# A change to a kernel

A Trainium2 kernel in raw Bass. Each change is traced through the code before it is run; then its result is given, and at the end why.

## The inputs

The reference program's inputs, by name, type and shape:

~~~text
x: float32 [128, 64, 128]
ctx_1024: float32 [128, 64, 128]
mask_1x1xSxS2_if1: int32 [1, 1, 64, 64]
mask_BxS2_if1: int32 [128, 64]
g_xattn: float32 [4]
g_ffn: float32 [4]
L0_xattn_Wq: float32 [128, 128]
L0_xattn_Wk: float32 [128, 128]
L0_xattn_Wv: float32 [128, 128]
L0_xattn_Wp: float32 [128, 128]
L0_xattn_bp: float32 [128]
L0_ffn_ln_gamma: float32 [128]
L0_ffn_ln_beta: float32 [128]
L0_ffn_router_w: float32 [8, 128]
L0_ffn_gate_up_w: float32 [8, 768, 128]
L0_ffn_down_w: float32 [8, 128, 384]
L0_ffn_shared_gate_up_w: float32 [256, 128]
L0_ffn_shared_down_w: float32 [128, 128]
L1_xattn_Wq: float32 [128, 128]
L1_xattn_bq: float32 [128]
L1_xattn_Wk: float32 [128, 128]
L1_xattn_bk: float32 [128]
L1_xattn_Wv: float32 [128, 128]
L1_xattn_bv: float32 [128]
L1_xattn_Wo: float32 [128, 128]
L1_xattn_bo: float32 [128]
L1_ffn_gate_w: float32 [8, 128]
L1_ffn_gate_b: float32 [8]
L1_ffn_rms_w: float32 [8]
L1_ffn_w1: float32 [8, 128, 256]
L1_ffn_b1: float32 [8, 256]
L1_ffn_w2: float32 [8, 256, 128]
L1_ffn_b2: float32 [8, 128]
L2_xattn_w_q: float32 [128, 128]
L2_xattn_w_k: float32 [128, 128]
L2_xattn_w_v: float32 [128, 128]
L2_xattn_w_o: float32 [128, 128]
L2_ffn_weight: float32 [128, 128]
L2_ffn_bias: float32 [128]
L3_xattn_Wq: float32 [16, 128, 8]
L3_xattn_bq: float32 [16, 8]
L3_xattn_Wk: float32 [16, 128, 8]
L3_xattn_bk: float32 [16, 8]
L3_xattn_Wv: float32 [16, 128, 8]
L3_xattn_bv: float32 [16, 8]
L3_xattn_Wo: float32 [128, 128]
L3_xattn_bo: float32 [128]
L3_ffn_router_w: float32 [8, 128]
L3_ffn_w1: float32 [8, 512, 128]
L3_ffn_b1: float32 [8, 512]
L3_ffn_w2: float32 [8, 128, 512]
L3_ffn_b2: float32 [8, 128]
~~~

## The kernel

This version passes the check below. Parts that the changes do not touch are left out, as marked.

~~~python
from contextlib import ExitStack
import numpy as np
import concourse.bass as bass
from concourse import mybir
F32 = mybir.dt.float32
F16 = mybir.dt.float16
BF16 = mybir.dt.bfloat16
F8 = mybir.dt.float8e4
I32 = mybir.dt.int32
ALU = mybir.AluOpType
ACT = mybir.ActivationFunctionType
AX = mybir.AxisListType.X
P = 128
BATCH, SEQ, D = 128, 64, 128
H, DH = 16, 8
# ... lines 16 to 18 left out
CW = LT * P
CHUNKS = TILES // LT
# ... lines 21 to 51 left out
def program(nc, a, out):
    xg = nc.dram_tensor("xg", (XROWS, XW), F32, kind="Internal").ap()
    yg = nc.dram_tensor("yg", (YROWS, D), F32, kind="Internal").ap()
    rawd = nc.dram_tensor("rawd", (2, 2, P, CW), F32, kind="Internal").ap()
    with ExitStack() as ctx:
# ... lines 57 to 91 left out
        vsum = sb("vsum", [P, 2, CW])
# ... lines 93 to 183 left out
        raw_ok, raw_ld = map(sem, ("raw_ok", "raw_ld"))
        raw_st = [sem("raw_st0"), sem("raw_st1")]
# ... lines 186 to 214 left out
        def val(i, u, per, plus):
            return per * u + plus if i is None else i * (2 * per) + (per * u + plus)
# ... lines 217 to 219 left out
        def xs(i, u, t, n=1):
            if i is None:
                return x_sb[:, (u * LT + t) * D:(u * LT + t + n) * D]
            return x_sb[:, bass.ds(i * (2 * CW) + (u * LT + t) * D, n * D)]
        def ctx_count(lay, i, u):
            n = 16 * (lay * (10 - u % 2) + u // 2 + 1)
            return n if i is None else i * 16 + n
        def v_ready(e, lay, i, u):
            if lay == 0:
                e.wait_ge(v_ok, val(i, u, 1, 1))
            else:
                e.wait_ge(q_ev, val(i, u, QUSES[lay], qbase(lay) + 2))
        def qbase(lay):
            return NP * sum(QUSES[:lay]) + (lay + 1 if lay else 0)
        def ahead(u, s, by):
            return u + (s + by) // LT, (s + by) % LT
        def v3(ap, n):
            return ap.rearrange("p (a b) -> p a b", a=n)
        block = ctx.enter_context(nc.Block())
        @block.sync
        def _(sp):
            nconst = [0]
            def load(dst, src, s=const_in, **kw):
                sp.dma_start(dst, src, **kw).then_inc(s, 16)
                nconst[0] += s is const_in
            x_tiles = x_sb[:, 0:TILES * D].rearrange("p (t d) -> p t d", d=D)
            x_dram = a["x"].rearrange("(t p) d -> p t d", p=P)
            load(x_tiles[:, 0:LT, :], x_dram[:, 0:LT, :], x_in)
            for dst, name in ((ident, "ident"), (cosk, "cosk"), (sink, "sink"), (cosv, "cosv"), (sinv, "sinv"),
                              (vec, "vec"), (b1, "b1")):
                load(dst[:, :], a[name])
            load(rows[:, :, :], a["rows"])
            load(b2[:, :], a["b2"])
            load(rw[:, :, :], a["rw"])
            load(rbc[:, :, :], a["rbc"].broadcast_to([P, 4, E]))
            load(bias2[:, :], a["L2_bias"].broadcast_to([P, D]))
            load(wqs[:, 0, :], a["L2_w"])
            load(tri[:, :], a["tri"])
            load(tcon[:, :], a["tcon"].broadcast_to([P, 32 + NB + E * E]))
            load(tokc[:, :], a["tokc"])
            load(tg[:, :], a["gates"].broadcast_to([P, 8]))
            for b in range(2):
                load(m_int[b * SEQ:(b + 1) * SEQ, 0, 0, :], a["mask_qk"])
            assert nconst[0] == N_CONST
            sp.wait_ge(init, N_INIT)
            def attention(lay):
                load(w_att[:, 0:6 if lay == 0 else 4, :], a[f"watt{lay}"], watt_in)
                def load_ffn():
                    load(wsh if lay == 0 else w_ffn[:, 0:a["wffn1"].shape[1]], a[f"wffn{lay}"], wffn_in, max_dma_last_dim=8192)
                def ctx_load(i, u):
                    if i is None:
                        src = a["ctxT"][:, u * CW:(u + 1) * CW]
                        if u >= 2:
                            v_ready(sp, lay, i, u - 2)
                    else:
                        src = a["ctxT"][:, bass.ds(sp.snap(i * (2 * CW) + u * CW), CW)]
                        v_ready(sp, lay, i, u - 2)
                    sp.dma_start(ctxT[:, u % 2, :], src).then_inc(ctx_in[u % 2], 16)
                def spread_k(i, u):
                    b = u % 2
                    if lay == 0:
                        sp.wait_ge(kt_ok, val(i, u, 1, 1))
                    else:
# ... lines 283 to 288 stand in the diff
                    for b in range(2):
                        src = a["mask_bk"][:, b, at, :]
                        sp.dma_start(m_int[:, b, :, :], src.broadcast_to([P, LT, SEQ])).then_inc(mask_in, 16)
                def y_load(i, u):
                    m = MO[0]
                    if i is None:
                        src = yg[u * 2 * CW:(u + 1) * 2 * CW, :]
                        if u >= 2:
                            sp.wait_ge(m["c_ok"], u - 1)
                    else:
                        src = yg[bass.ds(sp.snap(i * (4 * CW) + u * 2 * CW), 2 * CW), :]
                        sp.wait_ge(m["c_ok"], val(i, u, 1, -1))
                    sp.dma_start(yin[u % 2], src.rearrange("(t p c) d -> p t c d", p=P, c=2)).then_inc(m[f"yi{u % 2}"], 16)
                if lay == 1:
                    y_load(None, 0)
                    y_load(None, 1)
                ctx_load(None, 0)
                ctx_load(None, 1)
                if lay == 0:
                    load(x_tiles[:, LT:, :], x_dram[:, LT:, :], x_rest)
                spread_k(None, 0)
                if lay == 2:
                    masks(None, 0)
                    masks(None, 1)
                ctx_load(None, 2)
                spread_k(None, 1)
# ... lines 315 to 320 stand in the diff
                    if lay == 2:
                        masks(i, u + 2)
                    spread_k(i, u + 2)
                if lay == 1:
                    y_load(None, 2)
                turn(None, 0)
                turn(None, 1)
                with sp.Fori(0, (CHUNKS - 6) // 2) as i:
                    turn(i, 2)
# ... lines 330 to 335 stand in the diff
                sp.wait_ge(ctx_in[0], 160 * (lay + 1))
                sp.wait_ge(ctx_in[1], 144 * (lay + 1))
            def experts(lay):
                m = MO[lay]
                sp.wait_ge(m["tab"], 1)
                for x in range(E):
                    row = sp.value_load(padrow[0:1, x:x + 1], min_val=0, max_val=XROWS - SLOT)
                    sp.dma_start(xg[bass.ds(row, SLOT), :], a["pads"][x * SLOT:(x + 1) * SLOT, :]).then_inc(pad_done, 16)
                sp.wait_ge(pad_done, 16 * E * (1 + lay // 3))
                for k in range(4):
                    sp.wait_ge(m[f"sd{k}"], 16 * 2 * GT * (NG // 4))
                def rows_in(j):
                    b = j % RBUF
                    if j >= RBUF:
                        sp.wait_ge(m["t_ps"], j - RBUF + 1)
                        sp.wait_ge(m["row"], 4 * (j - RBUF + 1))
                    row = sp.value_load(table[0:1, j, 0:1], min_val=0, max_val=XROWS - SLOT)
                    sp.dma_start(xin[:, b, :, :], xg[bass.ds(row, SLOT), :].rearrange("(t p) d -> p t d", p=P))                        .then_inc(m[f"xl{b}"], 16)
                for j in range(NB):
                    rows_in(j)
            def results_in():
                m = MO[3]
                for u in range(CHUNKS):
                    if u >= 4:
                        sp.wait_ge(m["c_ok"], u - 3)
                    sp.dma_start(yfin[u % 4], yg[u * 2 * CW:(u + 1) * 2 * CW, :].rearrange("(t p c) d -> p t c d", p=P, c=2))\
                        .then_inc(m[f"yi{u % 4}"], 16)
            attention(0)
            barrier(sp, 0)
            barrier(sp, 1)
            experts(0)
            barrier(sp, 2)
            attention(1)
            barrier(sp, 3)
            barrier(sp, 4)
            attention(2)
            barrier(sp, 5)
            attention(3)
            barrier(sp, 6)
            experts(3)
            barrier(sp, 7)
            results_in()
        @block.gpsimd
        def _(pool):
            e = pool
            for s in CREDITED:
                e.sem_inc(s, K0)
            n_init = [0]
            def fill(ap, v):
                e.memset(ap, v).then_inc(init, 1)
                n_init[0] += 1
            fill(x_sb[:, TILES * D:], 0.0)
            fill(mhalf[:, :], -0.5)
            fill(ones[:, :], 1.0)
# ... lines 390 to 436 left out
            def y_sum(i, u):
                m = MO[0]
                e.wait_ge(m[f"yi{u % 2}"], 16 * (u // 2 + 1) if i is None else i * 16 + 16 * (u // 2 + 1))
                e.tensor_tensor(yin[u % 2][:, :, 0, :], yin[u % 2][:, :, 0, :], yin[u % 2][:, :, 1, :], ALU.add)\
                    .then_inc(m["y2"], 1)
            def attention(lay):
# ... lines 443 to 454 left out
                def turn(i, u):
# ... lines 456 to 459 left out
                    if i is not None or u + 2 <= CHUNKS:
# ... lines 461 to 605 left out
        def _(act):
# ... lines 607 to 611 left out
            def xt(ph, i, u):
                n = val(i, u, 1, ph * NP + 1)
                e.wait_ge(xt_ps, n)
                if i is not None or u >= 2:
# ... lines 616 to 626 left out
            def k_out(lay, i, u):
                n0 = lay * NK
                if i is not None or u + n0 > 0:
                    e.wait_ge(kexp_in, val(i, u, 16 * H, 16 * H * n0))
                if i is not None or u >= 2:
                    e.wait_ge(s_ps, val(i, u - 1, LT, K0 + lay * NS))
                kw = {} if lay in (0, 2) else {"bias": vec[:, (1 if lay == 1 else 4):(2 if lay == 1 else 5)]}
                q_use(lay, i, u, 0, kT[:, :], **kw)
                if lay == 0:
                    if i is not None or u > 0:
                        e.wait_ge(v_ok, val(i, u, 1, 0))
                    q_use(lay, i, u, 1, kv_rot[:, :])
            def v_out(lay, i, u):
                if lay == 0:
                    if i is not None or u > 0:
                        e.wait_ge(v_ok, val(i, u, 1, 0))
                    q_use(lay, i, u, 2, v32[:, :])
                    e.wait_ge(kt_ok, val(i, u, 1, 1))
                    q_use(lay, i, u, 3, kv_rot[:, :])
                    return
                e.wait_ge(q_ps, val(i, u, 3, qbase(lay) + 2))
                if i is not None or u >= 2:
                    e.wait_ge(pv_ps, val(i, u - 1, LT, K0 + lay * TILES))
                for par in range(2):
                    rows_ = slice(64 * par, 64 * par + 64)
                    ins = e.activation(v2[rows_, u % 2, :, :].rearrange("p t (x y) -> p (t x) y", y=32)[:, :, DH * par:DH * par + DH],
                                       v3(psY[rows_, :], 64), ACT.Copy)
                ins.then_inc(q_ev, 1)
            def v_place(u):
                e.wait_ge(rope1, 5 * u + 5)
                if u >= 2:
                    e.wait_ge(pv_ps, val(None, u - 1, LT, K0))
                for par in range(2):
                    rows_ = slice(64 * par, 64 * par + 64)
                    m = e.activation(v2[rows_, u % 2, :, :].rearrange("p t (x y) -> p (t x) y", y=32)[:, :, DH * par:DH * par + DH],
                                     v3(v32[rows_, :], 64), ACT.Copy)
                m.then_inc(v_ok, 1)
            def q_out(lay, i, u):
                if i is not None or u >= 2:
                    e.wait_ge(s_ps, val(i, u - 1, LT, K0 + lay * NS))
                kw = {} if lay in (0, 2) else {"bias": vec[:, (8 if lay == 1 else 9):(9 if lay == 1 else 10)]}
                q_use(lay, i, u, QUSES[lay] - 1, qT[:, u % 2, :], scale=ATTN_SCALE, **kw)
            def exps(lay, i, u, s):
                e.wait_ge(s_sub, val(i, u, LT, K0 + lay * NS + s + 1))
                e.activation(sc[:, s % 2], sc[:, s % 2], ACT.Exp).then_inc(p_ok, 1)
            def p_high(lay, i, u, s):
                e.wait_ge(t_ps, val(i, u, LT, K0 + lay * NT + s + 1))
                e.wait_ge(pv_ps, val(i, u, LT, K0 + lay * TILES + s - 1))
                e.activation(pT[:, s % 2, :], psT[:, :], ACT.Copy).then_inc(pt_ok, 1)
            def heads_out(lay, i, u, h):
                e.wait_ge(pv_ps, val(i, u, LT, K0 + lay * TILES + 2 * h + 2))
                if h == 0 and (i is not None or u > 0 or lay > 0):
                    n = 16 * (lay * (CHUNKS // 2) + (u + 1) // 2)
                    e.wait_ge(raw_st[(u + 1) % 2], n if i is None else i * 16 + n)
                e.activation(raw[:, :, 2 * P * h:2 * P * h + 2 * P], psO[:, :].rearrange("p (a n) -> p a n", a=2), ACT.Copy)\
                    .then_inc(raw_ok, 1)
                if h == 1:
# ... lines 684 to 696 stand in the diff
                e.activation(rden[:, :], vsum[:, 1, :], ACT.Ln).then_inc(ln_d, 1)
                e.wait_ge(ln_d, val(i, u, 1, lay * CHUNKS + 1))
                e.activation(rden[:, :], rden[:, :], ACT.Exp, scale=-1.0).then_inc(rd_ok, 1)
            def bias_out(lay):
                if lay == 2:
                    return
                if lay != 0:
                    e.activation(kv_rot[:, 0:P], ident[:, :], ACT.Identity, bias=vec[:, (2 if lay == 1 else 5):(3 if lay == 1 else 6)],
                                 scale=0.0).then_inc(bv_ok, 1)
                e.wait_ge(gb_ps, lay - lay // 3 + 1)
                e.activation(gbo[:, :], psX[:, 0:D], ACT.Copy, scale=tg[:, lay:lay + 1]).then_inc(gb_ok, 1)
            def attention(lay):
                e.preload_act_table_set("natural_log_exp_and_others")
                bias_out(lay)
                k_out(lay, None, 0)
                v_out(lay, None, 0)
                xt(ATT[lay], None, 0)
                q_out(lay, None, 0)
                k_out(lay, None, 1)
                xt(ATT[lay], None, 1)
                exps(lay, None, 0, 0)
                exps(lay, None, 0, 1)
                p_high(lay, None, 0, 0)
                def turn(i, u):
                    for s in range(LT):
                        if s == 1:
                            q_out(lay, i, u + 1)
                        if s == 3 and (i is not None or u + 2 <= CHUNKS):
                            xt(ATT[lay], i, u + 2)
                        if s == 2 and (i is not None or u > 0):
                            inverse(lay, i, u - 1)
                        p_high(lay, i, *ahead(u, s, 1))
# ... lines 729 to 737 stand in the diff
                turn(None, 0)
                turn(None, 1)
                with e.Fori(0, (CHUNKS - 4) // 2) as i:
                    turn(i, 2)
# ... lines 742 to 748 stand in the diff
                    e.wait_ge(FQ["q8"], val(i, u, 1, -2))
                    if u >= 4:
                        e.wait_ge(FQ["y_ps"], val(i, u, 1, -3))
                    e.sem_inc(s_go, 1)
                    e.activation(xq16[:, :], xq8[:, :], ACT.Copy).then_inc(FQ["q16"], 1)
                def y_out(i, u):
                    e.wait_ge(FQ["y_ps"], val(i, u, 1, -2))
                    if u >= 4:
                        e.wait_ge(FQ["x"], val(i, u, 1, -3))
                    e.activation(y16[:, :], psQ[:, :], ACT.Copy).then_inc(FQ["y16"], 1)
                e.preload_act_table_set("natural_log_exp_and_others")
                k_out(lay, None, 0)
                v_out(lay, None, 0)
                xt(ATT[lay], None, 0)
                q_out(lay, None, 0)
                k_out(lay, None, 1)
                xt(ATT[lay], None, 1)
                exps(lay, None, 0, 0)
                exps(lay, None, 0, 1)
                p_high(lay, None, 0, 0)
                def turn(i, u):
                    inside = u < CHUNKS
                    quantised = 3 <= u < CHUNKS + 3
                    for s in range(LT):
                        if s == 1 and inside:
                            q_out(lay, i, u + 1)
                        if s == 3 and u + 2 <= CHUNKS:
                            xt(ATT[lay], i, u + 2)
                        if s == 2 and 0 < u <= CHUNKS:
                            inverse(lay, i, u - 1)
                        if inside:
                            p_high(lay, i, *ahead(u, s, 1))
# ... lines 781 to 789 stand in the diff
                        if s % 2 == 1 and inside:
                            heads_out(lay, i, u, s // 2)
                    if quantised:
                        y_out(i, u)
                for u in range(4):
                    turn(None, u)
                with e.Fori(0, (CHUNKS - 6) // 2) as i:
                    turn(i, 4)
                    turn(i, 5)
                for u in range(CHUNKS - 2, CHUNKS + 3):
                    turn(None, u)
            def attention_routed(lay):
                m = MO[lay]
                def turned(c):
                    e.wait_ge(m["xt_ps"], c + 1)
                    if c >= 1:
                        e.wait_ge(m["r_ps"], c)
                    if lay == 0:
                        e.activation(xTd[lay][:, :], psX[:, :], ACT.Identity, bias=vec[:, 7:8], scale=vec[:, 6:7])\
                            .then_inc(m["xt_sb"], 1)
                    else:
                        e.activation(xTd[lay][:, :], psX[:, :], ACT.Copy).then_inc(m["xt_sb"], 1)
                def logits_out(c):
                    e.wait_ge(m["r_ps"], c + 1)
                    if c >= 2:
                        e.wait_ge(m["seq"], MSTEPS[lay] * (c // 2 - 1) + 2)
                    b = c % 2 * LT * E
                    e.activation(lgt[:, b:b + LT * E], psX[:, 0:LT * E], ACT.Copy).then_inc(m["lg"], 1)
                def expo(g):
                    e.wait_ge(m["seq"], MSTEPS[lay] * g + 2)
                    e.activation(mlg[:, 1, :], mlg[:, 0, :], ACT.Exp).then_inc(m["exp"], 1)
                def expo2(g):
                    e.wait_ge(m["seq"], MSTEPS[lay] * g + 13)
                    e.activation(mcol[:, 6, :], mcol[:, 5, :], ACT.Exp).then_inc(m["exp"], 1)
                def rank_out(g):
                    e.wait_ge(m["rank_ps"], g + 1)
                    if g >= 1:
                        e.wait_ge(m["seq"], MSTEPS[lay] * (g - 1) + 21)
                    e.activation(rnk[:, :], psX[:, GT * E:2 * GT * E], ACT.Copy).then_inc(m["rk"], 1)
                e.preload_act_table_set("natural_log_exp_and_others")
                bias_out(lay)
                k_out(lay, None, 0)
                v_out(lay, None, 0)
                xt(ATT[lay], None, 0)
                q_out(lay, None, 0)
                if lay == 0:
                    v_place(0)
                k_out(lay, None, 1)
                xt(ATT[lay], None, 1)
                exps(lay, None, 0, 0)
                exps(lay, None, 0, 1)
                p_high(lay, None, 0, 0)
                for u in range(CHUNKS + 4):
                    inside = u < CHUNKS
                    c = u - 3
                    for s in range(LT):
                        if s == 0 and u >= 5 and u % 2 == 1:
                            expo((u - 5) // 2)
                        if s == 1 and inside:
                            q_out(lay, None, u + 1)
                        if s == 3 and u >= 5 and u % 2 == 1:
                            rank_out((u - 5) // 2)
                            if lay == 0:
                                expo2((u - 5) // 2)
                        if s == 3 and u + 2 <= CHUNKS:
                            xt(ATT[lay], None, u + 2)
                        if s == 2 and 0 < u <= CHUNKS:
                            inverse(lay, None, u - 1)
                        if inside:
                            p_high(lay, None, *ahead(u, s, 1))
# ... lines 860 to 875 stand in the diff
                f = FF[1]
                e.wait_ge(f["r_seq"], val(i, u, RSTEPS[1], REXP[1][0]))
                e.activation(rt[:, 4, :], rt[:, 3, :], ACT.Exp, scale=2.0 * float(np.sqrt(E))).then_inc(f["r_exp"], 1)
            def feed_forward(lay):
                if lay == 2:
                    return
                ph = FFP[lay]
                f, nb = FF[lay], sum(GROUPS[lay])
                def block_act(i, u, hb):
                    n = u * nb + hb
                    e.wait_ge(f["up_ps"], val(i, u, nb, K0 + hb + 1))
                    e.wait_ge(f["dn_ps"], val(i, u, nb, K0 + hb - 3))
                    e.activation(hbuf[:, n % 4, :], psU[n % 4], ACT.Gelu, bias=b1[:, hb:hb + 1]).then_inc(f["act_ok"], 1)
                e.wait_ge(b2_ps, 1)
                e.activation(gbo[:, :], psY[:, 0:D], ACT.Copy).then_inc(b2_ok, 1)
                xt(ph, None, 0)
                route_exp(None, 0)
                with e.Fori(0, CHUNKS // 2) as i:
                    for u in range(2):
                        for hb in range(nb):
                            block_act(i, u, hb)
                            if hb == 4:
                                xt(ph, i, u + 1)
                            if hb == 10:
                                route_exp(i, u + 1)
            def shared_expert():
                def xt_in(c):
                    e.wait_ge(sh_t, CHUNKS + c + 1)
                    if c >= 2:
                        e.wait_ge(su_ps, c - 1)
                    e.activation(xT[:, c % 2, :], psX[:, :], ACT.Identity, bias=vec[:, 7:8], scale=vec[:, 6:7]).then_inc(sh_xt, 1)
                def silu(c):
                    e.wait_ge(su_ps, c + 1)
                    if c >= 2:
                        e.wait_ge(su_h, c - 1)
                    e.activation(sg[:, c % 2, :], psU[2 * (c % 2)], ACT.Silu).then_inc(su_act, 1)
                xt_in(0)
                xt_in(1)
                for c in range(CHUNKS):
                    silu(c)
                    if c + 2 < CHUNKS:
                        xt_in(c + 2)
            def experts(lay):
                m, n = MO[lay], HB[lay]
                def turned(j):
                    e.wait_ge(m["t_ps"], j + 1)
                    if j >= 2:
                        e.wait_ge(m["up_ps"], (j - 1) if lay == 0 else 2 * (j - 1))
                    if lay == 0:
                        e.activation(xgT[:, j % 2, :], psX[:, 0:SLOT], ACT.Identity, bias=vec[:, 7:8], scale=vec[:, 6:7])\
                            .then_inc(m["t_sb"], 1)
                    else:
                        e.activation(xgT[:, j % 2, :], psX[:, 0:SLOT], ACT.Copy).then_inc(m["t_sb"], 1)
# ... lines 929 to 990 left out
        def _(pe):
# ... lines 992 to 994 left out
            def ln_t(ph, i, u):
                n = val(i, u, 1, ph * NP + 1)
                e.wait_ge(ln_xn, n)
                if ph in ATT and (i is not None or u >= 4):
                    e.wait_ge(x_up, val(i, u - 4, 1, K0 + ATT.index(ph) * CHUNKS + 1))
                if ph in ATT and i is None and u in (1, 2, 3):
                    e.wait_ge(xt_sb, ph * NP + u)
                if ph not in ATT and (i is not None or u > 0):
# ... lines 1003 to 1006 left out
            def q_free(lay, i, u, j):
                n0 = qbase(lay) + j
                if i is not None or QUSES[lay] * u + n0 > 0:
# ... lines 1010 to 1058 left out
            def weigh(lay, i, u, s):
                b = u % 2
                if s == 0:
                    v_ready(e, lay, i, u)
                if s % 2 == 0 and (i is not None or lay + u + s > 0):
                    e.wait_ge(raw_ok, val(i, u, 2, lay * 2 * CHUNKS + s // 2))
                e.wait_ge(pt_ok, val(i, u, LT, lay * NT + s + 1 + K0))
                for half in range(2):
                    for hi in range(2):
                        for c in range(4):
                            at = (c + 4 * hi) * P + 64 * half
                            to = hi * 2 * P + s % 2 * P + 64 * half
                            m = e.matmul(psO[32 * c:32 * c + 32, to:to + 64],
                                         v2[:, b, 2 * s + half, 64 * c + 32 * hi:64 * c + 32 * hi + 32],
                                         pT[:, s % 2, at:at + 64], start=True, stop=True)
                m.then_inc(pv_ps, 1)
            def bias_row(lay):
                if lay == 2:
                    return
                if lay != 0:
                    e.wait_ge(bv_ok, lay - lay // 3)
                    e.matmul(psX[:, 0:D], kv_rot[:, 0:P], w_att[:, 3, :], start=True, stop=False)
                e.matmul(psX[:, 0:D], ones[0:1, :], rows[0:1, lay, :], start=(lay == 0), stop=True).then_inc(gb_ps, 1)
                e.wait_ge(gb_ok, lay - lay // 3 + 1)
            def out_proj(lay, i, u):
                e.wait_ge(at_sb, val(i, u, 1, lay * CHUNKS + 1 + K0))
                if i is not None or u + 3 <= CHUNKS:
                    e.wait_ge(xt_sb, val(i, u + 3, 1, ATT[lay] * NP + 1))
                elif u >= 1:
                    e.wait_ge(x_up, val(i, u, 1, lay * CHUNKS + K0))
                for t in range(LT):
                    m = e.matmul(psX[:, t * D:(t + 1) * D], aT[:, t * P:(t + 1) * P], w_att[:, 3, :], start=True, stop=True)
                m.then_inc(y_ps, 1)
            def attention(lay):
                e.wait_ge(watt_in, 16 * (lay + 1))
                bias_row(lay)
                k_proj(lay, None, 0)
                v_proj(lay, None, 0)
                ln_t(ATT[lay], None, 0)
                q_proj(lay, None, 0)
                k_proj(lay, None, 1)
                ln_t(ATT[lay], None, 1)
                scores(lay, None, 0, 0)
                scores(lay, None, 0, 1)
                p_turn(lay, None, 0, 0)
                def turn(i, u):
                    for s in range(LT):
                        scores(lay, i, *ahead(u, s, 2))
                        if s == 1:
                            q_proj(lay, i, u + 1)
                        if s == 3 and (i is not None or u + 2 <= CHUNKS):
                            ln_t(ATT[lay], i, u + 2)
                        p_turn(lay, i, *ahead(u, s, 1))
# ... lines 1112 to 1118 stand in the diff
                turn(None, 0)
                turn(None, 1)
                with e.Fori(0, (CHUNKS - 4) // 2) as i:
                    turn(i, 2)
                    turn(i, 3)
                turn(None, CHUNKS - 2)
                turn(None, CHUNKS - 1)
                out_proj(lay, None, CHUNKS - 1)
            def attention_quantised(lay):
                def turn_x(i, u):
                    e.wait_ge(FQ["xn"], val(i, u, 1, -2))
                    e.wait_ge(x_up, val(i, min(u, CHUNKS + 1), 1, K0 + lay * CHUNKS - 1))
                    for t in range(LT):
                        m = e.transpose(psX[:, t * P:(t + 1) * P], xnq[:, t, :], ident[:, :])
                    m.then_inc(FQ["t_ps"], 1)
                def linear(i, u):
                    if u >= CHUNKS:
                        e.wait_ge(FQ["y16"], u - 3)
                    e.wait_ge(FQ["q16"], val(i, u, 1, -2))
                    e.wait_ge(q_ev, val(i, min(u + 2, CHUNKS + 1), QUSES[lay], qbase(lay) + 1))
                    for t in range(LT):
                        m = e.matmul(psQ[:, t * D:(t + 1) * D], xq16[:, t * P:(t + 1) * P], wq16[:, :], start=True, stop=True)
                    m.then_inc(FQ["y_ps"], 1)
                e.wait_ge(wq_ok, 8)
                e.wait_ge(watt_in, 16 * (lay + 1))
                k_proj(lay, None, 0)
                v_proj(lay, None, 0)
                ln_t(ATT[lay], None, 0)
                q_proj(lay, None, 0)
                k_proj(lay, None, 1)
                ln_t(ATT[lay], None, 1)
                scores(lay, None, 0, 0)
                scores(lay, None, 0, 1)
                p_turn(lay, None, 0, 0)
                def turn(i, u):
                    inside = u < CHUNKS
                    quantised = 3 <= u < CHUNKS + 3
                    for s in range(LT):
                        if inside:
                            scores(lay, i, *ahead(u, s, 2))
                        if s == 1 and inside and u >= 4:
                            e.wait_ge(FQ["y16"], val(i, u, 1, -3))
                        if s == 1 and inside:
                            q_proj(lay, i, u + 1)
                        if s == 1 and quantised:
                            turn_x(i, u)
                        if s == 3 and quantised:
                            e.wait_ge(FQ["q8"], val(i, u, 1, -2))
                        if s == 3 and u + 2 <= CHUNKS:
                            ln_t(ATT[lay], i, u + 2)
                        if inside:
                            p_turn(lay, i, *ahead(u, s, 1))
# ... lines 1171 to 1177 stand in the diff
                        if s == 3 and 0 < u <= CHUNKS:
                            out_proj(lay, i, u - 1)
                for u in range(4):
                    turn(None, u)
                with e.Fori(0, (CHUNKS - 6) // 2) as i:
                    turn(i, 4)
                    turn(i, 5)
                for u in range(CHUNKS - 2, CHUNKS + 3):
                    turn(None, u)
            def attention_routed(lay):
                m = MO[lay]
                def turn_x(c):
                    e.wait_ge(m["xn"], c + 1)
                    e.wait_ge(x_up, K0 + lay * CHUNKS + c + 2 if c + 2 <= CHUNKS else K0 + (lay + 1) * CHUNKS)
                    for t in range(LT):
                        mm = e.transpose(psX[:, t * P:(t + 1) * P], ring[c // 2 % 4][:, c % 2 * LT + t, 0:D], ident[:, :])
                    mm.then_inc(m["xt_ps"], 1)
                def route(c):
                    e.wait_ge(m["xt_sb"], c + 1)
                    for t in range(LT):
                        mm = e.matmul(psX[:, t * E:(t + 1) * E], xTd[lay][:, t * P:(t + 1) * P], rw[:, 0 if lay == 0 else 2, :],
                                      start=True, stop=True)
                    mm.then_inc(m["r_ps"], 1)
                def rank(g):
                    e.wait_ge(m["seq"], MSTEPS[lay] * g + 18)
                    out8 = psX[:, GT * E:2 * GT * E].rearrange("p (t x) -> p t x", t=GT)
                    e.matmul(out8, tri16[:, :], mask16[:, :, :], start=True, stop=False)
                    for t in range(GT - 1):
                        e.matmul(out8[:, t + 1:, :], ones16[:, :], mask16[:, t:t + 1, :].broadcast_to([P, GT - 1 - t, E]),
                                 start=False, stop=False, skip_group_check=True)
                    e.matmul(out8, ones16[:, :], macc[:, lay // 3, g % 2, :].rearrange("p (a x) -> p a x", a=1)
                             .broadcast_to([P, GT, E]), start=False, stop=True).then_inc(m["rank_ps"], 1)
                e.wait_ge(watt_in, 16 * (lay + 1))
                bias_row(lay)
                k_proj(lay, None, 0)
                v_proj(lay, None, 0)
                ln_t(ATT[lay], None, 0)
                q_proj(lay, None, 0)
                k_proj(lay, None, 1)
                ln_t(ATT[lay], None, 1)
                scores(lay, None, 0, 0)
                scores(lay, None, 0, 1)
                p_turn(lay, None, 0, 0)
                for u in range(CHUNKS + 4):
                    inside = u < CHUNKS
                    c = u - 3
                    for s in range(LT):
                        if inside:
                            scores(lay, None, *ahead(u, s, 2))
                        if s == 1 and inside:
                            q_proj(lay, None, u + 1)
                        if s == 1 and 0 <= c < CHUNKS:
                            turn_x(c)
                        if s == 2 and 0 <= c < CHUNKS:
                            route(c)
                        if s == 3 and 0 <= c < CHUNKS:
                            e.wait_ge(m["lg"], c + 1)
                        if s == 3 and u >= 5 and u % 2 == 1:
                            rank((u - 5) // 2)
                        if inside:
                            p_turn(lay, None, *ahead(u, s, 1))
                        if s == 3 and u >= 5 and u % 2 == 1:
                            e.wait_ge(m["rk"], (u - 5) // 2 + 1)
                        if s == 3 and u + 2 <= CHUNKS:
                            ln_t(ATT[lay], None, u + 2)
                        if inside:
# ... lines 1244 to 1250 stand in the diff
                e.wait_ge(m["seq"], MSTEPS[lay] * (NG - 1) + 20)
                e.matmul(psO[:, 0:E], ones16[:, :], macc[:, lay // 3, NG % 2, :], start=True, stop=True).then_inc(m["cnt_ps"], 1)
            def router(i, u):
                f = FF[1]
                e.wait_ge(xt_sb, val(i, u, 1, FFP[1] * NP + 1))
                if i is not None or u > 0:
                    e.wait_ge(f["r_seq"], val(i, u - 1, RSTEPS[1], REXP[1][0]))
                for t in range(LT):
                    m = e.matmul(psQ[:, t * E:(t + 1) * E], xT[:, u % 2, t * P:(t + 1) * P], rw[:, 1, :],
                                 start=True, stop=True)
                m.then_inc(f["r_ps"], 1)
            def shared_expert():
                def turn_in(c):
                    e.wait_ge(sh_n, CHUNKS + c + 1)
                    if c >= 1:
                        e.wait_ge(sh_xt, CHUNKS + c)
                    for t in range(LT):
                        m = e.transpose(psX[:, t * P:(t + 1) * P], xnb[c % 2][:, t, :], ident[:, :])
                    m.then_inc(sh_t, 1)
                def up(c):
                    e.wait_ge(sh_xt, CHUNKS + c + 1)
                    if c >= 2:
                        e.wait_ge(su_h, c - 1)
                    x = xT[:, c % 2, :]
                    e.matmul(psU[2 * (c % 2)], wsh[:, 0:P], x, start=True, stop=True)
                    e.matmul(psU[2 * (c % 2) + 1], wsh[:, P:2 * P], x, start=True, stop=True).then_inc(su_ps, 1)
                def down(c):
                    e.wait_ge(su_h, c + 1)
                    if c >= 2:
                        e.wait_ge(su_x, c - 1)
                    for t in range(LT):
                        m = e.matmul(psG[c % 2][:, t * D:(t + 1) * D], hbuf[:, c % 2, t * P:(t + 1) * P], wsh[:, 2 * P:3 * P],
                                     start=True, stop=True)
                    m.then_inc(sd_ps, 1)
                turn_in(0)
                turn_in(1)
                up(0)
                for c in range(CHUNKS):
                    if c + 2 < CHUNKS:
                        turn_in(c + 2)
                    if c + 1 < CHUNKS:
                        up(c + 1)
                    down(c)
            def experts(lay):
                m, n = MO[lay], HB[lay]
                def turn_x(j):
                    b = j % RBUF
                    e.wait_ge(m[f"xl{b}"], 16 * (j // RBUF + 1))
                    if j >= 1:
                        e.wait_ge(m["t_sb"], j)
                    for t in range(2):
                        mm = e.transpose(psX[:, t * P:(t + 1) * P], xin[:, b, t, 0:D], ident[:, :])
                    mm.then_inc(m["t_ps"], 1)
# ... lines 1304 to 1402 left out
        def _(dve):
# ... lines 1404 to 1438 left out
            def ln_apply(ph, i, u):
# ... lines 1440 to 1442 left out
                if i is not None or ph * NP + u > 0:
# ... lines 1444 to 1449 left out
            def shift(lay, i, u, s):
# ... lines 1451 to 1453 left out
                src = v3(psS[:, :], H)
                e.tensor_reduce(mx[:, :], src, AX, ALU.max).then_inc(s_max, 1)
                e.wait_ge(s_max, n)
                e.tensor_tensor(sc[:, s % 2], src, over_keys(mx[:, :]), ALU.subtract).then_inc(s_sub, 1)
            def normalise(lay, i, u):
                e.wait_ge(y_ps, val(i, u, 1, K0 + lay * CHUNKS))
                e.wait_ge(raw_ld, val(i, u, 32, 32 * (lay * CHUNKS + 1)))
                e.wait_ge(rd_ok, val(i, u, 1, lay * CHUNKS + 1))
                e.tensor_tensor(aT[:, :], vsum[:, 0, :], rden[:, :], ALU.mult).then_inc(at_sb, 1)
# ... lines 1463 to 1481 left out
            def attention(lay):
# ... lines 1483 to 1494 left out
                def turn(i, u):
                    more = i is not None or u + 2 <= CHUNKS
                    for s in range(LT):
# ... lines 1498 to 1500 left out
                        if s == 0:
                            if lay == 1 and u + 2 < CHUNKS:
                                combine(i, u + 2)
                            if i is not None or u >= 2:
# ... lines 1505 to 1511 left out
                        if s == 2 and (i is not None or u > 0):
# ... lines 1513 to 1523 left out
            def attention_quantised(lay):
# ... lines 1525 to 1561 left out
                def turn(i, u):
                    inside = u < CHUNKS
                    for s in range(LT):
                        if inside:
                            shift(lay, i, *ahead(u, s, 2))
                        if s == 0:
                            if 2 <= u < CHUNKS + 2:
                                x_update(lay, i, u - 2)
                            if inside:
# ... lines 1571 to 1593 left out
            def attention_routed(lay):
# ... lines 1595 to 1700 left out
                for u in range(CHUNKS + 5):
# ... lines 1702 to 1704 left out
                    inside = u < CHUNKS
                    for s in range(LT):
                        if inside:
# ... lines 1708 to 2015 left out
~~~

## The check

Each version is built for the chip and then run in the instruction-level simulator with its race detector on. The run must end, and the outputs must be finite and agree with the reference within bounds. A version can fail by a data race, a semaphore race, a deadlock, NaN or inf, wrong values, a read of memory that it has not written, or a refusal by the build. The simulator fills memory that was never written with NaN and refuses most reads of bytes that still belong to an earlier tile.

## Change 1, to the kernel above

~~~diff
--- before.py
+++ after.py
@@ -283,6 +283,13 @@
                         sp.wait_ge(q_ev, val(i, u, QUSES[lay], qbase(lay) + 1))
                     for h in range(H):
                         sp.dma_start(kexp[DH * h:DH * h + DH, b, h % PAIRS, :], kT[DH * h:DH * h + DH, :]).then_inc(kexp_in, 16)
+                def heads_in(i, u):
+                    b = u % 2
+                    e_ = 16 * (lay * (CHUNKS // 2) + u // 2 + 1)
+                    sp.wait_ge(raw_st[b], e_ if i is None else i * 16 + e_)
+                    src = rawd[b].rearrange("h (c v j) n -> (h c) v j n", c=4, v=2)
+                    for v in (1, 0):
+                        sp.dma_start(vsum[:, v, :], src[:, v, :, :]).then_inc(raw_ld, 16)
                 def masks(i, u):
                     at = slice(u * LT, u * LT + LT) if i is None else bass.ds(sp.snap(i * (2 * LT) + u * LT), LT)
                     sp.wait_ge(m_ok, val(i, u, 1, 1))
@@ -315,6 +322,8 @@
                 if lay in (0, 1):
                     load_ffn()
                 def turn(i, u):
+                    if i is not None or u > 0:
+                        heads_in(i, u - 1)
                     ctx_load(i, u + 3)
                     if lay == 1 and u + 3 < CHUNKS:
                         y_load(i, u + 3)
@@ -330,6 +339,7 @@
                     turn(i, 3)
                 for u in range(CHUNKS - 4, CHUNKS):
                     turn(None, u)
+                heads_in(None, CHUNKS - 1)
                 sp.wait_ge(kexp_in, 16 * H * NK * (lay + 1))
                 if lay == 2:
                     sp.wait_ge(mask_in, 32 * NK)
@@ -684,13 +694,6 @@
                     e.wait_ge(raw_ok, val(i, u, 2, lay * 2 * CHUNKS + 2))
                     e.wait_ge(at_sb, val(i, u, 1, K0 + lay * CHUNKS))
                     e.dma_start(rawd[u % 2].rearrange("h p n -> p h n"), raw[:, :, :]).then_inc(raw_st[u % 2], 16)
-            def heads_in(lay, i, u):
-                b = u % 2
-                n = 16 * (lay * (CHUNKS // 2) + u // 2 + 1)
-                e.wait_ge(raw_st[b], n if i is None else i * 16 + n)
-                src = rawd[b].rearrange("h (c v j) n -> (h c) v j n", c=4, v=2)
-                for v in (1, 0):
-                    e.dma_start(vsum[:, v, :], src[:, v, :, :]).then_inc(raw_ld, 16)
             def inverse(lay, i, u):
                 e.wait_ge(raw_ld, val(i, u, 32, 32 * (lay * CHUNKS + 1)))
                 e.wait_ge(at_sb, val(i, u, 1, K0 + lay * CHUNKS))
@@ -729,9 +732,7 @@
                         exps(lay, i, *ahead(u, s, 2))
                         if s == 0:
                             v_out(lay, i, u + 1)
-                        if s == 0 and (i is not None or u > 0):
-                            heads_in(lay, i, u - 1)
-                        if s == 2:
+                        if s == 1:
                             k_out(lay, i, u + 2)
                         if s % 2 == 1:
                             heads_out(lay, i, u, s // 2)
@@ -742,7 +743,6 @@
                     turn(i, 3)
                 turn(None, CHUNKS - 2)
                 turn(None, CHUNKS - 1)
-                heads_in(lay, None, CHUNKS - 1)
                 inverse(lay, None, CHUNKS - 1)
             def attention_quantised(lay):
                 def to16(i, u):
@@ -781,9 +781,7 @@
                             exps(lay, i, *ahead(u, s, 2))
                         if s == 0 and inside:
                             v_out(lay, i, u + 1)
-                        if s == 0 and 0 < u <= CHUNKS:
-                            heads_in(lay, i, u - 1)
-                        if s == 2 and inside:
+                        if s == 1 and inside:
                             k_out(lay, i, u + 2)
                         if s == 2 and quantised:
                             to16(i, u)
@@ -860,16 +858,14 @@
                             exps(lay, None, *ahead(u, s, 2))
                         if s == 0 and inside:
                             v_out(lay, None, u + 1)
-                        if s == 0 and 0 < u <= CHUNKS:
-                            heads_in(lay, None, u - 1)
+                        if s == 1 and inside and lay == 0:
+                            v_place(u + 1)
+                        if s == 1 and inside:
+                            k_out(lay, None, u + 2)
                         if s == 1 and 0 <= c < CHUNKS:
                             turned(c)
                         if s == 2 and 0 <= c < CHUNKS:
                             logits_out(c)
-                        if s == 2 and inside and lay == 0:
-                            v_place(u + 1)
-                        if s == 2 and inside:
-                            k_out(lay, None, u + 2)
                         if s % 2 == 1 and inside:
                             heads_out(lay, None, u, s // 2)
             def route_exp(i, u):
@@ -1112,7 +1108,7 @@
                         weigh(lay, i, u, s)
                         if s == 0:
                             v_proj(lay, i, u + 1)
-                        if s == 2:
+                        if s == 1:
                             k_proj(lay, i, u + 2)
                         if s == 3 and (i is not None or u > 0):
                             out_proj(lay, i, u - 1)
@@ -1171,7 +1167,7 @@
                             weigh(lay, i, u, s)
                         if s == 0 and inside:
                             v_proj(lay, i, u + 1)
-                        if s == 2 and inside:
+                        if s == 1 and inside:
                             k_proj(lay, i, u + 2)
                         if s == 3 and quantised:
                             linear(i, u)
@@ -1244,7 +1240,7 @@
                             weigh(lay, None, u, s)
                         if s == 0 and inside:
                             v_proj(lay, None, u + 1)
-                        if s == 2 and inside:
+                        if s == 1 and inside:
                             k_proj(lay, None, u + 2)
                         if s == 3 and 0 < u <= CHUNKS:
                             out_proj(lay, None, u - 1)
~~~

### Trace

**Step 1. Hunks in order.**
- SP gains `heads_in(i, u)`: waits `raw_st[b]`, reads DRAM `rawd[b]`, writes `vsum[:, 1]` and `vsum[:, 0]`, adds 2×16 to `raw_ld`.
- SP `turn` calls `heads_in(i, u - 1)` first, when chunk > 0.
- SP calls `heads_in(None, CHUNKS - 1)` after the last turn.
- ACT loses its `heads_in` and all calls in the three attention bodies.
- ACT `k_out(u + 2)` moves from s=2 to s=1 in the three bodies; in layer 0, `v_place(u + 1)` moves also, ahead of `turned`.
- PE `k_proj(u + 2)` moves from s=2 to s=1 in the three bodies.

**Step 2. Are the new counts right?** TILES is 128·64/128 = 64; `ctx_in` closes at 160 and 144, that is 10 and 9 loads for chunks 0..18, so LT = 4 and CHUNKS = 16. Each parity of `raw_st` gets 8 stores per layer, 128. Chunk 0, layer 0: `e_` = 16. Loop trip i=0, `turn(i, 2)` gives `heads_in(i, 1)`: b=1, wait 16, correct for chunk 1. `turn(i, 3)`: b=0, wait 32, correct for chunk 2. Trip i=4, `turn(i, 3)`: chunk 10, wait 64+32 = 96, the sixth even store. Then chunks 11..14 come from turns 12..15 and chunk 15 from the tail: b=1, wait 128. Layer 3 adds 384. Every chunk is loaded exactly once, and `raw_ld` reaches 32·16 per layer, as `inverse` and `normalise` expect.

**Step 3. Can SP overwrite `vsum` while an older chunk is being read?** SP itself waits for no `at_sb`. Take `heads_in(5)`. It waits the store of chunk 5, which ACT issues only after `e.wait_ge(at_sb, val(i, u, 1, K0 + lay * CHUNKS))`, that is after `normalise(4)`. That multiply read `vsum[:, 0]`, and had waited `rd_ok`, which follows the Ln of `vsum[:, 1]`. So both readers of chunk 4 precede the store, and the store's full 16 precedes SP's load. The dependency is transitive but complete.

**Step 4. `rawd` and `raw`.** Store 7 reuses `rawd[1]` after load 5. It waits for `normalise(6)`, which waits `raw_ld` at 32·7 and therefore covers load 5. `raw` is overwritten by `heads_out(6, 0)` after `raw_st[1]` ≥ 16·3 in layer 0, the store of chunk 5, and that wait stays on ACT. Removing ACT's own wait in `heads_in` removes no needed protection.

**Step 5. Could DMAs in flight share a semaphore ambiguously?** The Trainium skill warns that two DMAs in flight on one semaphore can fill each other's count. The two halves of one chunk share `raw_ld`, but both waiters require both, 32. The next pair cannot begin before `at_sb` of the previous chunk, which waited for the full count. Stores of one parity are separated by the `raw_st` wait of the chunk between them. No early satisfaction is found.

**Step 6. Does SP's order close a cycle?** Before `heads_in(u-1)`, SP must finish turn u-1: `ctx_load(u+2)`, perhaps `y_load(u+2)` and `masks(u+1)`, then `spread_k(u+1)`. With u=6: `ctx_load(8)` waits V of chunk 6, evacuated in ACT turn 5 at s=0, or placed at s=1 in layer 0. `y_load(8)` waits `c_ok` 7, combine of chunk 6, issued in DVE turn 4. `spread_k(7)` waits `k_out(7)`, ACT turn 5 at s=1. In layer 0 it waits `kt_ok` 8, which ACT needs in `v_out(7)` at turn 6, s=0, before `inverse(5)` at s=2. Thus that count cannot depend on load 5. The producer of `m_ok` is left out, but its value for chunk 7 is needed on the way to the following chunks.

In the other direction, store 5 is at the end of ACT turn 5. Its prefix needs `exps(6, 1)`, hence K of chunk 6, spread in SP turn 4. SP then blocks in `heads_in(5)` with nothing that turn 5 needs behind it. `ctx_load(9)` follows and feeds `k_proj(9)` in PE turn 7. No printed cycle.

At the tail, turn 15 does `heads_in(14)`, `ctx_load(18)`, `spread_k(17)`; then comes `heads_in(15)`. `k_out(17)` is at ACT turn 15, s=1, before store 15. The layer-0 K rotation is left out.

**Step 7. Moved `k_proj` and `k_out`: does the queue of PSUM uses keep its order?** PE turn u gives V(u+1) at s=0, Q(u+1) at s=1, then K(u+2) at s=1. ACT gives `v_out(u+1)`, `q_out(u+1)` at the top of s=1, then `k_out(u+2)`. Both sides have the same sequence as before. `q_free` therefore asks for evacuations already earlier on ACT. In the quantised body the `y16` wait stands before `q_proj`, so K also follows it; `linear` at s=3 still waits for K of u+2.

**Step 8. Can `k_out` run before old K is consumed?** At u=4 it handles chunk 6 and waits `s_ps` for four scores of every chunk through 4. At s=1 PE has first issued `scores(4, 3)`, since `ahead(4, 1, 2)` = (4, 3). ACT has just passed `exps(4, 3)`. `kexp_in` for spreads 0..5 comes from SP turn 3. So `kT` and `kexp[:, 0]` are free. PE reaches K after `weigh(4, 1)`, whose odd s skips the `raw_ok` wait, so the later `heads_out(4, 0)` does not block it. `turn_x` at s=1 already preceded `weigh(u, 1)`, needed by old `heads_out(u, 0)`.

**Step 9. Layer 0, `v_place(u+1)` before `inverse(u-1)`.** Its `pv_ps` wait covers chunks through u-1, already finished when `heads_out(u-1, 1)` ran. Placement before `k_out(u+2)` keeps the `v_ok` wait for u+2 satisfiable. But `rope1` ≥ 5(u+1)+5 now must arrive before ACT reaches `heads_out(u, 0)`, `logits_out` and `inverse(u-1)`. If the rotation stood behind `normalise(u-1)` on its engine, ACT would block. Those lines are left out; printed inputs of the rotation, `q_use` 2 and 3, are issued at s=0. This remains a risk without a shown failure.

**Step 10. Operands.** The SP load uses the same DRAM view and the same `vsum` halves as the removed ACT load: 128 partitions, 512 fp32. In the view, h steps 128 rows and c 32, so `(h c)` merges. SP and ACT both issue HWDGE copies by the Trainium skill; there is no cast. No `snap` is added.

**Step 11. Forecast.** No printed line gives a race, a wrong count or a cycle. The riskiest new access is SP's write of `vsum`, closed by ACT's `at_sb` wait before the store and SP's `raw_st` wait. The remaining doubt is a deadlock through the unseen place of `rope1`. A pass is expected.

Verdict before the run: it passes the check (chance of passing: 75 in 100).

### Result

The version passed the check.

## Why change 1 passed

A near version deadlocked:

~~~text
DeadlockException: Deadlock detected!
simulate(): machine quiescent with 17 timeline(s) still parked — deadlock:
  core 0 I-115: parked on SemWait { wait: SyncWait { sync_type: semaphore, id: 124, ant_name: Some("v_ok"), wait_mode: sem_ge_imm, wait_value: Some(2), wait_reg: None }, receive_overhead_ns: 0 }
  core 0 I-13285: parked on SemWait { wait: SyncWait { sync_type: semaphore, id: 136, ant_name: Some("raw_ok"), wait_mode: sem_ge_imm, wait_value: Some(1), wait_reg: None }, receive_overhead_ns: 12 }
[cut]
~~~

From that version to this one:

~~~diff
--- before.py
+++ after.py
@@ -859,4 +859,6 @@
                         if s == 0 and inside:
                             v_out(lay, None, u + 1)
+                        if s == 1 and inside and lay == 0:
+                            v_place(u + 1)
                         if s == 1 and inside:
                             k_out(lay, None, u + 2)
@@ -865,6 +867,4 @@
                         if s == 2 and 0 <= c < CHUNKS:
                             logits_out(c)
-                        if s == 2 and inside and lay == 0:
-                            v_place(u + 1)
                         if s % 2 == 1 and inside:
                             heads_out(lay, None, u, s // 2)
~~~

The easiest break is layer 0 in `attention_routed`. `k_out(lay, None, u + 2)` waits `e.wait_ge(v_ok, val(i, u, 1, 0))`, so the call for chunk 2 in turn 0 needs `v_ok` ≥ 2. Before the loop `v_place(0)` has raised it to 1. Only `v_place(1)` raises it to 2, on the same in-order ACT stream. In this version `v_place(u + 1)` stands at `s == 1` directly before `k_out`, so the count is queued ahead of its waiter.

The near version left `v_place(u + 1)` at `s == 2` after `k_out` had moved to `s == 1`. ACT then parks on `v_ok` ≥ 2, the same count on which the message's I-115 waits, and never reaches the increment. `heads_out(0, 0)`, later in `s == 1`, is not issued either, so `raw_ok` stays below 1. I-13285, parked on `raw_ok` value 1, is likely PE in `weigh` at `s == 2`. The rule comes from the code: a wait must not precede its sole producer on one engine's stream.

The SP move holds because the ACT store of `raw` waits `at_sb` for the previous chunk, and `heads_in` waits for that store in `raw_st[b]`. Together these order the overwrite of `vsum` after both its readers.

On a chip. No chip run of this version is shown, and a pass in the simulator leaves that open.

The trace in hindsight. Step 9 decides the case: "Placement before `k_out(u+2)` keeps the `v_ok` wait for u+2 satisfiable" names the order that the near version lacked, though it does not work out the value 2 in turn 0. Steps 3 and 4 close the `vsum`, `rawd` and `raw` reuse; their counts recompute (load 5 within 32·7, and 16·3 for the odd stores 1, 3 and 5). Step 2's 96 and 128 also hold.

Step 9 left open where the rotation that raises `rope1` stands, and step 6 the producers of `m_ok` and of the K rotation. These rested on left-out lines; the pass settles that none deadlocks in the simulated run. The initial credits assumed in steps 3 and 8 are also unprinted.

To carry over. When a call is moved earlier in one engine's stream, list each semaphore it waits on and check, in the first trip with real counts, that any increment made by that same engine still comes before it. When a DMA moves to another queue, recheck which remaining wait orders its overwrite after the old readers.
